# A change to a kernel

A Trainium2 kernel in raw Bass. Each change is traced through the code before it is run; then its result is given, and at the end why.

## The inputs

The reference program's inputs, by name, type and shape:

~~~text
x: float32 [8, 256, 256]
ctx_1024: float32 [8, 256, 256]
mask_BxS2_ff1: float32 [8, 256]
g_xattn: float32 [2]
g_ffn: float32 [2]
L0_ffn_Wg: float32 [256, 16]
L0_ffn_bg: float32 [16]
L0_ffn_W1: float32 [16, 256, 1024]
L0_ffn_b1: float32 [16, 1024]
L0_ffn_W2: float32 [16, 1024, 256]
L0_ffn_b2: float32 [16, 256]
L1_xattn_wq: float32 [256, 256]
L1_xattn_wk: float32 [256, 256]
L1_xattn_wv: float32 [256, 256]
L1_xattn_ln_gamma: float32 [256]
L1_xattn_ln_beta: float32 [256]
L1_xattn_dense_w: float32 [256, 256]
L1_xattn_dense_b: float32 [256]
L1_ffn_rn_g: float32 [256]
L1_ffn_rn_b: float32 [256]
L1_ffn_router_w: float32 [8, 256]
L1_ffn_router_b: float32 [8]
L1_ffn_ln_g: float32 [8, 256]
L1_ffn_ln_b: float32 [8, 256]
L1_ffn_w1: float32 [8, 256, 1024]
L1_ffn_b1: float32 [8, 1024]
L1_ffn_w2: float32 [8, 1024, 256]
L1_ffn_b2: float32 [8, 256]
~~~

## The kernel

This version passes the check below. Parts that the changes do not touch are left out, as marked.

~~~python
from contextlib import ExitStack
import numpy as np
import concourse.bass as bass
from concourse import mybir
F32, BF16, I32 = mybir.dt.float32, mybir.dt.bfloat16, mybir.dt.int32
ACT = mybir.ActivationFunctionType
ALU = mybir.AluOpType
AX = mybir.AxisListType
P = 128
B, S, D = 8, 256, 256
NT = B * S // P
H, DH = 16, 16
HU = 8
NU = 2 * B
# ... lines 15 to 19 left out
class Unit:
    def __init__(self, c, reg=None):
        self.c, self.reg = c, reg
    def __add__(self, d):
        return Unit(self.c + d, self.reg)
    def __sub__(self, d):
        return Unit(self.c - d, self.reg)
    def times(self, a, b=0):
        return a * self.c + b if self.reg is None else self.reg * (4 * a) + (a * self.c + b)
    def over4(self, a, b=0):
        return a * (self.c // 4) + b if self.reg is None else self.reg * a + (a * (self.c // 4) + b)
    def tile(self):
        return 2 * (self.c // 2) if self.reg is None else self.reg * 4 + 2 * (self.c // 2)
    def turn(self, m, a):
        k = a * (self.c // m + 1)
        return k if self.reg is None else self.reg * (a * (4 // m)) + k
    def mod(self, m):
        return self.c % m
    def valid(self):
        return self.reg is not None or 0 <= self.c < NU
    def prepared(self):
        return self.reg is not None or 0 <= self.c <= NU
TICKS = {}
def wait(e, sem, value):
    if not isinstance(value, int):
        e.wait_ge(sem, value)
        if e.engine in TICKS:
            e.sem_inc(TICKS[e.engine], 1)
    elif value > 0:
        e.wait_ge(sem, value)
LOOP_FROM, LOOPS = 3, 2
GROUPS = ((0, 2), (2, 4), (4, 8), (8, 12), (12, 16))
STATISTICS_AT = {-2: 1, 0: 2, 1: 3, 2: 4}
# ... lines 53 to 59 stand in the diff
        step(Unit(n))
    with e.Fori(0, LOOPS, 1) as i:
        for j in range(4):
            step(Unit(LOOP_FROM + j, i))
    for n in range(LOOP_FROM + 4 * LOOPS, last + 1):
        step(Unit(n))
def attention(nc, top, a, K):
    x_sb, ctx_sb, gates, identf = K["x"], K["ctx"], K["gates"], K["identf"]
    rows_ln, route = K["ln_b"], K["route"]
    x, ctx_in, g_x, g_f = a["x"], a["ctx_1024"], a["g_xattn"], a["g_ffn"]
    with ExitStack() as ctx:
        sb = lambda n, s, d: ctx.enter_context(nc.sbuf_tensor("a_" + n, s, d))
        ps = lambda n, s, d: ctx.enter_context(nc.psum_tensor(n, s, d))
        sem = top
        stats, mv, vare, mhalf, rstd, nmr = K["ln"]
# ... lines 75 to 96 left out
        M = ps("M", [P, 512], F32)
# ... lines 98 to 102 left out
        s_st, s_rs, s_dv = sem("s_st"), sem("s_rs"), sem("s_dv")
# ... lines 104 to 110 left out
        s_xw, s_zr, s_nm = sem("s_xw"), sem("s_zr"), sem("s_nm")
        lin = K["lin"]
# ... lines 113 to 115 left out
        logits = M[:, 0:NT * E0].rearrange("p (t e) -> p t e", e=E0)
        route.place_banks(xT_turned, logits)
        def sync(e):
            def load(dst, src, i, s):
                t0, t1 = GROUPS[i]
                e.dma_start(dst[:, t0:t1, :], src.rearrange("b (c p) d -> p (b c) d", p=P)[:, t0:t1, :]).then_inc(s[i], 16)
            load(x_sb, x, 0, s_x)
            load(ctx_sb, ctx_in, 0, s_cx)
            e.dma_start(gates[:, 0:2], g_x.rearrange("(a n) -> a n", a=1).to_broadcast([P, 2])).then_inc(s_g, 16)
            e.dma_start(gates[:, 4:6], g_f.rearrange("(a n) -> a n", a=1).to_broadcast([P, 2])).then_inc(s_g, 16)
# ... lines 126 to 165 left out
            e.wait_ge(s_q6[NU % 4], 96 * (NU // 4 + 1))
            e.wait_ge(s_zr, 1)
            clear_rows(e, K["y0"], K)
        def pool(e):
# ... lines 170 to 200 left out
            def rsqrt(g):
                sl = slice(*GROUPS[g])
                e.wait_ge(s_st, g + 1)
                e.tensor_tensor(rstd[:, sl], vare[:, sl], mhalf[:, sl], ALU.pow).then_inc(s_rs, 1)
# ... lines 205 to 208 left out
            def step(n):
# ... lines 210 to 214 left out
                first = n.reg is None and n.c < 0
# ... lines 216 to 239 left out
                if (n + 2).prepared() and not first:
                    copy_ctx(n + 3)
                if n.valid():
# ... lines 243 to 249 left out
                if n.reg is None and n.c in ROOT_AT:
                    rows_ln.root(e, ROOT_AT[n.c])
            over_units(e, step, -2, NU)
            e.memset(K["zeros"][:], 0.0).then_inc(s_zr, 1)
            e.memset(K["onesb"][:], 1.0).then_inc(s_zr, 1)
            e.memset(K["tri"][:], 1.0).then_inc(s_zr, 1)
            e.memset(K["onesf"][:], 1.0).then_inc(s_zr, 1)
            e.wait_ge(s_zr, 4)
# ... lines 258 to 263 stand in the diff
                wait(e, s_tt, (n - 2).times(1, 1))
                for c in range(2):
                    t = n.tile() + c
                    e.activation(qn[:, n.mod(2), c:c + 1, :], x_sb[:, bass.ds(t, 1), P * n.mod(2):P * n.mod(2) + P],
                                 ACT.Identity, bias=nmr[:, bass.ds(t, 1)], scale=rstd[:, bass.ds(t, 1)]).then_inc(s_qn, 1)
            def evac(m, g):
# ... lines 270 to 272 left out
                e.activation(ot[:], O[:, 0:S], ACT.Copy).then_inc(s_oe, 1)
# ... lines 274 to 278 left out
            def step(n):
                m, u = n - 2, n + 2
                first = n.reg is None and n.c < 0
                if first:
                    if n.c == -1:
                        e.wait_ge(s_nm, 2)
                    normalise(n + 3)
                if m.valid():
                    exps(m, 0)
                if n.reg is None and n.c == NU + 2:
                    route.keep_turned_scalar(e, 4)
                if (m - 1).valid():
                    evac(m - 1, 1)
                if u.prepared():
# ... lines 293 to 297 left out
                    e.activation(parts[:, u.mod(2), 0:6:5, :], M[:].rearrange("p (s t) -> p s t", s=2),
                                 ACT.Copy).then_inc(s_p1, 1)
# ... lines 300 to 303 left out
                if (n - 1).valid():
# ... lines 305 to 309 left out
                    e.activation(mts[:, w.mod(2)], MT, ACT.Copy).then_inc(s_mte, 1)
# ... lines 311 to 316 left out
                if n.reg is None and n.c in (1, 2):
                    e.wait_ge(s_nm, 2 * n.c + 1)
                if u.prepared() and not first and not (n.reg is None and n.c == 0):
                    normalise(n + 3)
            e.wait_ge(s_nm, 1)
# ... lines 322 to 324 left out
            e.activation(gates[:, 2:4], gates[:, 0:2], ACT.Tanh).then_inc(s_tg, 1)
            e.activation(gates[:, 6:8], gates[:, 4:6], ACT.Tanh).then_inc(s_tg, 1)
            over_units(e, step)
            route.keep_turned_scalar(e, 5)
        def vector(e):
            def shift(g):
                sl = slice(*GROUPS[g])
                e.wait_ge(s_rs, g + 1)
                e.scalar_tensor_tensor(nmr[:, sl], mv[:, sl, 0], -1.0, rstd[:, sl], ALU.mult, ALU.mult).then_inc(s_nm, 1)
            def statistics(g):
# ... lines 335 to 337 left out
                for t in range(t0, t1):
                    e.bn_stats(stats[:, t, :], x_sb[:, t, :]).then_inc(s_dv, 1)
                e.wait_ge(s_dv, t0 + t1)
                for t in range(t0, t1):
                    e.bn_aggr(mv[:, t, :], stats[:, t, :]).then_inc(s_dv, 1)
                e.wait_ge(s_dv, 2 * t1)
                e.tensor_scalar(vare[:, sl], mv[:, sl, 1], 1e-5, None, ALU.add).then_inc(s_st, 1)
                shift(g)
            statistics(0)
            def norm(m, g):
                tr = O[:, 0:S].rearrange("p (c h w) -> p c h w", c=2, w=32)
                wait(e, s_ot, m.times(2, g + 1))
                e.reciprocal(rz[:], tr[:, :, :, DH]).then_inc(s_xw, 1)
                wait(e, s_xw, m.times(4, 2 * g + 1))
                e.scalar_tensor_tensor(on[:].rearrange("p c (h d) -> p (c h) d", d=DH),
                                       O[:, 0:S].rearrange("p (a w) -> p a w", w=32)[:, :, 0:DH],
                                       gates[:, 2:3],
# ... lines 355 to 359 left out
                e.tensor_tensor(xs, xs, on[:], ALU.add).then_inc(s_xw, 1)
            def heads(n, a, b):
                for h in range(a, b):
                    wait(e, s_s1, n.times(HU, h + 1))
                    if h == 0:
                        wait(e, s_mp, (n - 2).times(4, 4))
                    e.tensor_reduce(nm[:, n.mod(2), h, :], S1[h % 2][:], axis=AX.X, op=ALU.max, negate=True
                                    ).then_inc(s_mx, 1)
            def step(n):
# ... lines 369 to 378 stand in the diff
                    e.tensor_tensor(res[:].rearrange("p (s t) -> p s t", s=2), M[:].rearrange("p (s t) -> p s t", s=2),
                                    parts[:, u.mod(2), 0:6:5, :], ALU.subtract).then_inc(s_r1, 1)
                if n.valid():
                    heads(n, 3, 4)
                if (m - 1).valid():
                    norm(m - 1, 1)
                if n.valid():
                    heads(n, 4, 8)
                if n.reg is None and n.c in STATISTICS_AT:
                    statistics(STATISTICS_AT[n.c])
                if n.reg is None and n.c <= 1:
# ... lines 390 to 413 stand in the diff
            e.wait_ge(s_cst, 18)
            def split_transposes(u):
                wait(e, s_qn, u.times(2, 2))
# ... lines 417 to 423 left out
            def max_transposes(m):
                wait(e, s_mp, m.times(4, 4))
                wait(e, s_r1, (m + 3).times(1, 1) if (m + 3).prepared() else NU + 1)
# ... lines 427 to 457 left out
            def values(m, g):
# ... lines 459 to 505 left out
            def router(step, u):
                if step == 0 and u == 1:
                    e.wait_ge(s_mx, HU * NU)
# ... lines 509 to 513 left out
                if step == 1 and u == 2:
                    e.wait_ge(s_mte, NU)
# ... lines 516 to 519 left out
            e.wait_ge(s_q6[NU % 4], 96 * (NU // 4 + 1))
        return Head(sync, tensor, scalar, vector, pool, None)
class Chain:
    def __init__(self, e, sem, count=0):
        self.e, self.sem, self.count = e, sem, count
# ... lines 525 to 528 left out
FF = 1024
NJ = FF // P
# ... lines 531 to 534 left out
SLOTS = PAIRS + E1 - 1
# ... lines 536 to 538 left out
        e.dma_start(table[i * 1024:(i + 1) * 1024, :].rearrange("(p c) d -> p c d", p=P),
                    K["zeros"][:].unsqueeze(1).to_broadcast([P, 8, D])).then_inc(K["s_zero"], 16)
        K["n_zero"] += 16
class RowNorm:
# ... lines 543 to 559 stand in the diff
        e.tensor_tensor(self.rstd[:, self.cols(g)], self.vare[:, self.cols(g)], self.mhalf[:, self.cols(g)],
                        ALU.pow).then_inc(self.s_rs, 1)
    def shift(self, e, g):
        e.wait_ge(self.s_rs, g + 1)
        e.scalar_tensor_tensor(self.nmr[:, self.cols(g)], self.mv[:, self.cols(g), 0], -1.0, self.rstd[:, self.cols(g)],
                               ALU.mult, ALU.mult).then_inc(self.s_nm, 1)
COPIED_BY_SCALAR = (4, 5, 7)
class Router:
    def __init__(self, sb, K):
        self.K = K
        self.wg, self.bg = sb("b_wg", [P, 2, E0], F32), sb("b_bg", [P, E0], F32)
        self.b1r, self.iw = sb("b_b1r", [P, P], F32), sb("b_iw", [P, E0], F32)
    def stage(self, sem, norm):
        self.norm = norm
# ... lines 574 to 581 stand in the diff
        e.dma_start(self.wg[:], a["L0_ffn_Wg"].rearrange("(k p) e -> p k e", p=P)).then_inc(self.s_par, 16)
        e.dma_start(self.bg[:], a["L0_ffn_bg"].rearrange("(o n) -> o n", o=1).to_broadcast([P, E0])).then_inc(self.s_par, 16)
        e.dma_start(self.b1r[:], a["L0_ffn_b1"].rearrange("e (j i) -> (e j) i", i=P)).then_inc(self.s_par, 16)
    def normalise(self, e, first, end):
        e.wait_ge(self.norm.s_nm, first // GT + 1)
        for t in range(first, end):
            e.tensor_scalar(self.xn[:, t, :], self.K["x"][:, t, :], self.norm.rstd[:, t:t + 1], self.norm.nmr[:, t:t + 1],
                            ALU.mult, ALU.add).then_inc(self.s_ln, 1)
    def normalise_scalar(self, e, first, end):
        e.wait_ge(self.norm.s_nm, first // GT + 1)
        for t in range(first, end):
            e.activation(self.xn[:, t, :], self.K["x"][:, t, :], ACT.Identity, bias=self.norm.nmr[:, t:t + 1],
                         scale=self.norm.rstd[:, t:t + 1]).then_inc(self.s_la, 1)
    def copied(self, e, u):
        if u in COPIED_BY_SCALAR:
            e.wait_ge(self.s_ta, COPIED_BY_SCALAR.index(u) + 1)
        else:
            e.wait_ge(self.s_te, u + 1 - sum(v < u for v in COPIED_BY_SCALAR))
    def turn(self, e, u):
# ... lines 601 to 605 left out
            self.copied(e, u - 2)
        for t in range(2):
            for k in range(2):
                i = e.transpose(self.T[u % 2][:, t, k, :], self.xn[:, 2 * u + t, P * k:P * k + P], self.K["identf"][:])
# ... lines 610 to 626 stand in the diff
    sh = [P, NT, ne]
    c(e.tensor_reduce(mx, lg, axis=AX.X, op=ALU.max))
    c(e.tensor_tensor(w, lg, mx.unsqueeze(2).to_broadcast(sh), ALU.is_equal))
    c(e.tensor_tensor(w, w, iw, ALU.mult))
# ... lines 631 to 635 left out
def prefix_counts(e, counts, oh, ne, tri, ones):
    i = e.matmul(counts.rearrange("p t e -> p (t e)"), tri[:], oh[:].rearrange("p t e -> p (t e)"),
                 start=True, stop=True)
    for t in range(NT - 1):
        n = NT - 1 - t
        i = e.matmul(counts[:, t + 1:NT, :], ones[:], oh[:, t:t + 1, :].to_broadcast([P, n, ne]),
# ... lines 642 to 650 stand in the diff
    return HP, [ps(f"Y{i}", [P, 512]) for i in (1, 0)][::-1], T
def expert_tiles(nc, sem, pre, K, tiles, rows_dram, y_dram, table, func, cols, load, load_small, side, head, banks):
    w1, w2, s_w1, s_w2, ready = K["w1"], K["w2"], K["s_w1"], K["s_w2"], K["w_ready"]
    WR = len(s_w1)
    GR, YR = 8, 4
    AHEAD = GR - 2
    with ExitStack() as ctx:
# ... lines 658 to 664 left out
        HP, Y, T = banks
        states = [t[:] for t in T] + [HP[i // 2][:, i % 2 * 4:i % 2 * 4 + 4, :].rearrange("p a b -> p (a b)") for i in range(4)]
        turned, product = [t[:, 0:D] for t in T], [HP[1][:, 4 * i:4 * i + 4, :].rearrange("p a b -> p (a b)") for i in range(2)]
        s_rw = [sem(f"{pre}rw{i}") for i in range(GR)]
        s_in = [sem(f"{pre}in{i}") for i in range(4)]
        s_b2 = [sem(f"{pre}b2{i}") for i in range(4)]
        s_st = [sem(f"{pre}st{i}") for i in range(YR)]
        s_t, s_te, s_hp, s_h, s_d, s_y = (sem(pre + n) for n in ("t", "te", "hp", "h", "d", "y"))
        def landed(n, ring):
            return 16 * (n // ring + 1)
        with nc.Block() as block:
            @block.sync
            def _(e):
                def small(n):
                    r = n % 4
                    wait(e, s_h, 2 * (n - 4) + 2)
                    wait(e, s_te, n - 3)
                    wait(e, s_y, n - 3)
                    load_small(e, Unit(n), col[:, r], s_in[r], b2b[:, r], s_b2[r])
                def weights(n, second):
                    if ready <= n < tiles:
                        if second:
                            load(e, Unit(n), 1, w2[:, n % WR], s_w2[n % WR], lambda: wait(e, s_d, n - WR + 1))
                        else:
                            load(e, Unit(n), 0, w1[:, n % WR], s_w1[n % WR], lambda: wait(e, s_hp, 2 * (n - WR) + 2))
# ... lines 690 to 695 stand in the diff
                    if n + 2 < tiles:
                        small(n + 2)
                e.wait_ge(s_h, 2 * tiles)
                for r in range(YR):
                    e.wait_ge(s_st[r], landed(tiles - 1 - (tiles - 1 - r) % YR, YR))
                side.load_rows(e)
            @block.tensor
            def _(e):
                def turn_rows(n):
                    wait(e, s_rw[n % GR], landed(n, GR))
                    wait(e, s_te, n - 1)
                    for k in range(2):
                        i = e.transpose(T[n % 2][:, P * k:P * k + P], rows[:, n % GR, P * k:P * k + P], K["identf"][:])
                    i.then_inc(s_t, 1)
                def up(n):
                    r = n % 2
                    wait(e, s_te, n + 1)
                    wait(e, s_w1[n % WR], landed(n, WR))
                    for j in range(NJ):
                        if j % 4 == 0:
                            wait(e, s_h, 2 * (n - 2) + j // 4 + 1)
                        for k in range(2):
                            i = e.matmul(HP[r][:, j, :], w1[:, n % WR, k, P * j:P * j + P], rT[:, r, k, :],
# ... lines 719 to 721 left out
                def down(n):
                    r = n % 2
                    wait(e, s_w2[n % WR], landed(n, WR))
# ... lines 725 to 762 left out
            def _(e):
                def evac(n):
# ... lines 765 to 767 left out
                    e.tensor_copy(rT[:, r].rearrange("p k t -> p (k t)"), T[r][:, 0:2 * P]).then_inc(s_te, 1)
                def out(n):
                    wait(e, s_d, n + 1)
                    wait(e, s_b2[n % 4], landed(n, 4))
                    if n >= YR:
                        e.wait_ge(s_st[n % YR], landed(n - YR, YR))
# ... lines 774 to 786 left out
            def _(e):
                def fetch(n):
                    r = n % GR
                    wait(e, s_t, n - GR + 1)
                    e.indirect_dma_start(rows[:, r], None, rows_dram, bass.IndirectOffsetOnAxis(ap=table[:, n, 0:1], axis=0),
                                         bounds_check=TOK - 1, oob_is_err=False).then_inc(s_rw[r], 16)
                def store(n):
                    wait(e, s_y, n + 1)
                    e.indirect_dma_start(y_dram, bass.IndirectOffsetOnAxis(ap=table[:, n, 1:2], axis=0), yo[:, n % YR],
                                         None, bounds_check=y_dram.shape[0] - 1, oob_is_err=False).then_inc(s_st[n % YR], 16)
# ... lines 797 to 806 left out
                for r in range(YR):
                    e.wait_ge(s_st[r], 16 * ((tiles - 1 - r) // YR + 1))
def top2_tiles(nc, sem, K, table, cols, load, load_small, out, s_gt, head, banks):
    w1, w2, s_w1, s_w2, ready = K["w1"], K["w2"], K["s_w1"], K["s_w2"], K["w_ready"]
    WR, tiles = len(s_w1), SLOTS
    GR, YR = 8, 4
    AHEAD = GR - 2
    with ExitStack() as ctx:
# ... lines 815 to 822 left out
        HP, Y, T = banks
        s_rw = [sem(f"e1_rw{i}") for i in range(GR)]
# ... lines 825 to 828 left out
        s_t, s_te, s_hp, s_h, s_d, s_b, s_y, s_z = (sem("e1_" + n) for n in ("t", "te", "hp", "h", "d", "b", "y", "z"))
        def landed(n, ring):
            return 16 * (n // ring + 1)
        with nc.Block() as block:
            @block.sync
            def _(e):
                def small(n):
                    r = n % 4
                    wait(e, s_h, 2 * (n - 4) + 2)
                    wait(e, s_te, n - 3)
                    wait(e, s_b, n - 3)
                    load_small(e, Unit(n), col[:, r], s_in[r], b2b[:, r], s_b2[r])
                def weights(n, second):
                    if ready <= n < tiles:
                        if second:
                            load(e, Unit(n), 1, w2[:, n % WR], s_w2[n % WR], lambda: wait(e, s_d, n - WR + 1))
                        else:
                            load(e, Unit(n), 0, w1[:, n % WR], s_w1[n % WR], lambda: wait(e, s_hp, 2 * (n - WR) + 2))
# ... lines 847 to 856 left out
            def _(e):
                def turn_rows(n):
                    wait(e, s_rw[n % GR], landed(n, GR))
                    wait(e, s_te, n - 1)
# ... lines 861 to 863 left out
                def up(n):
                    r = n % 2
                    wait(e, s_te, n + 1)
                    wait(e, s_w1[n % WR], landed(n, WR))
# ... lines 868 to 875 left out
                def down(n):
                    r = n % 2
                    wait(e, s_w2[n % WR], landed(n, WR))
# ... lines 879 to 908 left out
            def _(e):
                def evac(n):
# ... lines 911 to 917 left out
                    i.then_inc(s_te, 1)
# ... lines 919 to 938 left out
            def _(e):
                outs = out.rearrange("b s d -> (b s) d")
                by = lambda n, i: bass.IndirectOffsetOnAxis(ap=table[:, n, i:i + 1], axis=0)
                def fetch(n):
                    r = n % GR
                    wait(e, s_t, n - GR + 1)
                    e.indirect_dma_start(rows[:, r], None, K["rows"], by(n, 0), bounds_check=TOK - 1, oob_is_err=False
                                         ).then_inc(s_rw[r], 16)
# ... lines 947 to 971 left out
                for r in range(YR):
                    e.wait_ge(s_os[r], 16 * ((tiles - 1 - r) // YR + 1))
# ... lines 974 to 987 left out
def list_scaled(e, rhs, part, token_tile, s):
    if part is not None:
        e.activation(rhs[:, :, 1, :], rhs[:, :, 0, :], ACT.Copy, scale=part[:, 0:1]).then_inc(s, 1)
# ... lines 991 to 1008 left out
def switch_layer(nc, sem, a, K, before):
    gates, route = K["gates"], K["route"]
    with ExitStack() as ctx:
# ... lines 1012 to 1015 left out
        s_b1, s_rt, s_sc, s_sd = (sem("b_" + n) for n in ("b1", "rt", "sc", "scaled"))
        lin = K["lin"]
        lin.place(ctx, nc)
        with ExitStack() as c2:
            sb2 = lambda n, s, d: c2.enter_context(nc.sbuf_tensor("b_" + n, s, d))
# ... lines 1021 to 1029 left out
            banks = tile_banks(nc, c2, "e0_")
            HP, (L, C), TT = banks
# ... lines 1032 to 1038 left out
            def route_sync(e):
                before.sync(e)
                load = lambda n, second: load_w0(e, a, Unit(n), second, K["w2" if second else "w1"][:, n],
                                                 K["s_w2" if second else "s_w1"][n])
                def ready(g):
                    e.wait_ge(route.s_ln, min(GT * g + GT, LATE))
# ... lines 1045 to 1072 stand in the diff
                e.wait_ge(s_sc, 16 * (NT // GT))
                e.wait_ge(K["s_zero"], K["n_zero"])
                e.wait_ge(s_tab, 1)
            def stored(e):
                e.wait_ge(s_tab, 2)
            def route_tensor(e):
                before.tensor(e)
                lin.turn(e, IN_START, turned)
                route.multiply(e, 2)
                route.multiply(e, 3)
                lin.multiply(e, IN_START, products)
# ... lines 1084 to 1090 left out
                e.transpose(biases[:, 1, 0:ROWS], lin.crow[:], K["identf"][0:ROWS, 0:ROWS]).then_inc(s_b1, 1)
                lin.project(e, IN_FIRST, IN_ROUTING, turned, products)
                keep_clock(e, C[:], K, 2)
                e.wait_ge(s_r2, AT_OH)
                e.wait_ge(s_b1, 3)
                prefix_counts(e, Cv, oh, E0, K["tri"], K["onesb"]).then_inc(s_cn, 1)
                lin.project(e, IN_ROUTING, IN_GAP, turned, products)
# ... lines 1098 to 1100 left out
            def route_scalar(e):
                before.scalar(e)
                copy = lambda o, i: e.activation(o, i, ACT.Copy)
                lin.keep_turned(e, copy, IN_START, turned)
# ... lines 1105 to 1110 stand in the diff
                lin.keep_turned(e, copy, IN_FIRST, turned)
                e.wait_ge(s_r2, AT_EX)
                e.activation(ex[:], ex[:], ACT.Exp).then_inc(s_ex, 1)
                lin.keep_product(e, copy, IN_FIRST, products, lin.value)
                lin.keep_turned(e, copy, IN_ROUTING, turned)
                lin.keep_turned(e, copy, IN_ROUTING + 1, turned)
# ... lines 1117 to 1119 left out
                lin.keep_product(e, copy, IN_ROUTING, products, lin.value)
                lin.keep_product(e, copy, IN_ROUTING + 1, products, lin.value)
            def route_vector(e):
                before.vector(e)
                route.normalise(e, EARLY, LATE)
                route.keep_turned_vector(e, 6)
                e.wait_ge(route.s_l, NT // 2)
                c = Chain(e, s_r2)
                mx, wm, pos, keep, sl, g, se = (t1[:, i, :] for i in range(7))
                c(e.tensor_tensor(lg[:], route.logits, route.bg[:].unsqueeze(1).to_broadcast([P, NT, E0]), ALU.add))
# ... lines 1130 to 1145 left out
                c(e.scalar_tensor_tensor(gk[:], g, gates[:, 6:7], keep, ALU.mult, ALU.mult))
                e.wait_ge(s_cn, 2)
                list_table(c, e, table, L[:, 256:256 + 3 * E0], E0, lf, li[:], s_tab)
            def load(e, n, second, dst, s, free):
                free()
                load_w0(e, a, n, second, dst, s)
            def load_small(e, n, col, s_col, b2, s_b2):
# ... lines 1153 to 1159 stand in the diff
    else:
        src = a["L0_ffn_W1"].rearrange("e (k p) f -> p (e k) f", p=P)[:, bass.ds(n.times(2), 2), :]
    e.dma_start(dst, src).then_inc(s, 16)
EPS_K, EPS_LN = 1e-6, 1e-6
HW = P + HU
ROWS = NT + 4
class KeysValues:
    def __init__(self, a, sb, sem, K, rows):
        self.a, self.K, self.key = a, K, rows
        self.wkv = sb("c_wkv", [P, 2, 2 * D], F32)
        self.ctxT = sb("c_ctxT", [P, 2, 2, P], F32)
        self.wq = sb("c_wq", [P, 2, D], F32)
        self.wd = sb("c_wd", [P, 2, D], F32)
        self.gam, self.bet = sb("c_gam", [P, D], F32), sb("c_bet", [P, D], F32)
        self.db = sb("c_db", [1, D], F32)
        self.crow = sb("c_row", [ROWS, P], F32)
        self.ccol = sb("c_col", [P, ROWS], F32)
        self.values = K["ctx"][:].rearrange("p t d -> p (t d)")[:, 0:VSLOTS * VW].rearrange("p (t w) -> p t w", w=VW)
        self.s_wkv, self.s_w, self.n_w = sem("c_wkv"), sem("c_w"), 16 * 8
        self.s_y0 = [sem(f"c_y0{i}") for i in range(len(Y0_GROUPS))]
        self.s_kt, self.s_ke, self.s_kp, self.s_kr, self.s_kc = (sem("kv_" + n) for n in ("kt", "ke", "kp", "kr", "kc"))
        self.s_hm, self.s_et, self.s_eb = sem("kv_hm"), sem("kv_et"), sem("kv_eb")
        self.s_kg, self.s_cm, self.s_cw, self.s_kb, self.s_ks, self.s_kf, self.s_kz, self.s_kd = (
            sem("kv_" + n) for n in ("kg", "cm", "cw", "kb", "ks", "kf", "kz", "kd"))
    def stage(self):
        flat = self.K["w2"][:].rearrange("p n j d -> p (n j d)")
        flat = flat[:, 2 * NJ * D:4 * NJ * D]
        self.y0 = self.K["w1"][:, 0:2].rearrange("p n k f -> p (n k f)").rearrange("p (t d) -> p t d", d=D)
        self.staging = flat[:, 4 * P:4 * P + (IN_FIRST + 1) * VW].rearrange("p (t w) -> p t w", w=VW)
    def staged(self, t):
        return self.staging[:, t, 1:1 + D]
    def slot(self, t):
        return t if t < IN_START else t - 1 if t > IN_START else NT
# ... lines 1193 to 1201 left out
    def load(self, e):
        a, s = self.a, self.s_w
        half = lambda n: a["L1_xattn_" + n].rearrange("(k p) n -> p k n", p=P)
        row = lambda n: a["L1_xattn_" + n].rearrange("(o n) -> o n", o=1)
        e.dma_start(self.wq[:], half("wq")).then_inc(s, 16)
        e.dma_start(self.wd[:], half("dense_w")).then_inc(s, 16)
        e.dma_start(self.gam[:], row("ln_gamma").to_broadcast([P, D])).then_inc(s, 16)
        e.dma_start(self.bet[:], row("ln_beta").to_broadcast([P, D])).then_inc(s, 16)
        e.dma_start(self.db[:], row("dense_b")).then_inc(s, 16)
        e.dma_start(self.crow[0:NT, :], a["mask_BxS2_ff1"].rearrange("b (c p) -> (b c) p", p=P)).then_inc(s, 16)
        e.dma_start(self.crow[NT:NT + 2, :], a["L1_xattn_ln_gamma"].rearrange("(k p) -> k p", p=P)).then_inc(s, 16)
        e.dma_start(self.crow[NT + 2:ROWS, :], a["L1_xattn_ln_beta"].rearrange("(k p) -> k p", p=P)).then_inc(s, 16)
# ... lines 1214 to 1227 left out
    def state(self, e, b, bank, s):
        for h in range(2):
            for c in range(2):
                t = 2 * b + c
                i = e.matmul(bank[:, 0:P + 1] if h == 0 else bank[:, D:D + P + 1], self.key[:, t, P * h:P * h + P],
                             self.values[:, self.slot(t), (P + 1) * h:(P + 1) * h + P + 1], start=(c == 0), stop=(c == 1))
# ... lines 1234 to 1239 left out
    def tensor_tail(self, e, banks):
        e.wait_ge(self.s_kd, NT)
        for b in range(STATES_EARLY):
            self.state(e, b, banks[b], self.s_et)
    def vector_tail(self, e, banks):
        e.wait_ge(self.s_hm, 5)
        for b in range(STATES_EARLY):
            e.wait_ge(self.s_et, b + 1)
            self.block_diagonal(e, b, banks[b], self.s_eb)
    def place(self, ctx, nc):
        sb = lambda n, s: ctx.enter_context(nc.sbuf_tensor("kv_" + n, s, F32))
        self.st, self.mv, self.rs = sb("st", [P, 2, 2, 6]), sb("mv", [P, 2, 2, 2]), sb("rs", [P, 2, 2])
        self.tk = sb("tk", [P, 2, 2 * D])
# ... lines 1253 to 1262 stand in the diff
            for i, (t0, t1) in enumerate(GROUPS):
                if t0 <= t < t1:
                    e.wait_ge(arrived[i], 16)
        for k in range(2):
            i = e.transpose(turned[t % 2][:, P * k:P * k + P], self.K["ctx"][:, t, P * k:P * k + P], self.K["identf"][:])
        i.then_inc(self.s_kt, 1)
    def multiply(self, e, t, product):
        e.wait_ge(self.s_wkv, 32)
        e.wait_ge(self.s_ke, t + 1)
        wait(e, self.s_kr, t - 1)
# ... lines 1273 to 1275 left out
    def project(self, e, first, end, turned, product, arrived=None):
        self.turn(e, first, turned, arrived)
        for t in range(first, end):
            if t + 1 < end:
                self.turn(e, t + 1, turned, arrived)
            self.multiply(e, t, product)
    def keep_turned(self, e, copy, t, turned):
        e.wait_ge(self.s_kt, t + 1)
        wait(e, self.s_kp, t - 1)
        copy(self.ctxT[:, t % 2].rearrange("p k t -> p (k t)"), turned[t % 2]).then_inc(self.s_ke, 1)
    def keep_product(self, e, copy, t, product, value):
        e.wait_ge(self.s_kp, t + 1)
        copy(self.key[:, t, :], product[t % 2][:, 0:D])
        copy(value(t), product[t % 2][:, D:2 * D]).then_inc(self.s_kr, 1)
    def keep(self, e, copy, first, end, turned, product, value):
        self.keep_turned(e, copy, first, turned)
        for t in range(first, end):
            if t + 1 < end:
                self.keep_turned(e, copy, t + 1, turned)
# ... lines 1295 to 1311 left out
    def tensor_free(self, e, tiles):
        e.wait_ge(self.s_ke, tiles)
        e.wait_ge(self.s_kr, tiles)
    def scalar(self, e, t):
        e.wait_ge(self.s_kb, 4 * t + 4)
        wait(e, self.s_kf, 5 * (t - 1))
        e.activation(self.rs[:, t % 2, :], self.mv[:, t % 2, :, 1], ACT.Sqrt, bias=self.eps[:]).then_inc(self.s_ks, 1)
# ... lines 1319 to 1332 left out
    def moments(self, e, t):
        r = t % 2
        e.wait_ge(self.s_kr, t + 1)
        for i, raw in enumerate((self.key[:, t, :], self.value(t))):
            e.bn_stats(self.st[:, r, i, :], raw).then_inc(self.s_kb, 1)
        e.wait_ge(self.s_kb, 4 * t + 2)
        for i in range(2):
            e.bn_aggr(self.mv[:, r, i, :], self.st[:, r, i, :]).then_inc(self.s_kb, 1)
# ... lines 1341 to 1354 left out
    def vector_head(self, e):
        e.wait_ge(self.s_w, self.n_w)
        e.wait_ge(self.s_kc, 2)
# ... lines 1358 to 1366 left out
    def pool(self, e, n):
        if n == 0:
            e.wait_ge(self.s_kr, NT)
# ... lines 1370 to 1391 left out
def linear_attention(nc, sem, a, K, out):
    x_sb, gates, lin = K["x"], K["gates"], K["lin"]
    wq, wd, db, gam, bet = lin.wq, lin.wd, lin.db, lin.gam, lin.bet
    with ExitStack() as ctx:
# ... lines 1396 to 1400 left out
        xT = sb("xT", [P, 2, 2, P])
# ... lines 1402 to 1418 left out
        flat = nc.dram_tensor("c_flat", [B, H, S, DH], F32, kind="Internal").ap()
# ... lines 1420 to 1422 left out
        UB, DNB = ([ps(f"{n}{i}") for i in range(2)] for n in ("U", "DN"))
        U, DN = ([v[:, 0:D] for v in ring] for ring in (UB, DNB))
        banks = DNB
# ... lines 1426 to 1440 left out
        with nc.Block() as block:
            @block.sync
            def _(e):
# ... lines 1444 to 1466 left out
                store_rows(e, out.rearrange("b s d -> (b s) d"), x_sb, K["s_kept"], ready=lambda g: e.wait_ge(s_x2, GT * g + GT))
                store_rows(e, K["rows"], z, K["s_kept"], ready=lambda g: e.wait_ge(s_zz, GT * g + GT))
# ... lines 1469 to 1512 left out
            def _(e):
# ... lines 1514 to 1573 left out
                def logits(t):
# ... lines 1575 to 1604 left out
            def _(e):
                e.wait_ge(s_cst, 4)
                def move_x(t):
                    e.wait_ge(s_tx, t + 1)
                    wait(e, s_u, t - 1)
                    e.activation(xT[:, t % 2].rearrange("p k t -> p (k t)"), TX[:, 0:D], ACT.Copy).then_inc(s_xe, 1)
                def apply(t):
                    e.wait_ge(s_rc, t + 1)
                    wait(e, s_qt, t - 1)
                    e.activation(qh[:, t % 2, :], U[t % 2], ACT.Copy, scale=rs[:, t % 2]).then_inc(s_ap, 1)
# ... lines 1615 to 1621 left out
                def root(t):
                    e.wait_ge(s_vq, t + 1)
                    e.activation(rs[:, t % 2], rs[:, t % 2], ACT.Sqrt, bias=eps[:, 0:1]).then_inc(s_sq, 1)
# ... lines 1625 to 1627 left out
                def move_out(t):
                    e.wait_ge(s_ot, t + 1)
                    wait(e, s_dd, t - 1)
                    e.activation(aT[:, t % 2].rearrange("p k t -> p (k t)"), OT[:, 0:D], ACT.Copy).then_inc(s_oe, 1)
                def apply_out(t):
                    e.wait_ge(s_r2, t + 1)
                    wait(e, s_x2, t - 1)
                    e.activation(dn[:, t % 2, :], DN[t % 2], ACT.Copy, scale=rs2[:, t % 2]).then_inc(s_dn, 1)
# ... lines 1636 to 1638 left out
                def move_z(t):
                    e.wait_ge(s_zt, t + 1)
                    wait(e, s_lg, t - 3)
                    e.activation(zT[:, t % 4].rearrange("p k t -> p (k t)"), ZT[t % 2], ACT.Copy).then_inc(s_ze, 1)
                for i in range(END):
# ... lines 1644 to 1657 left out
                    if i == 2:
                        e.wait_ge(s_cl, 1)
                        e.activation(colT[:], params, ACT.Copy).then_inc(s_cl, 1)
# ... lines 1661 to 1665 left out
            def _(e):
# ... lines 1667 to 1675 left out
                def measure_x(t):
                    e.wait_ge(s_ad, t + 1)
                    e.bn_stats(st[:, t % 4, 0, :], x_sb[:, t, :]).then_inc(s_bn, 1)
                def measure(t):
                    r = t % 2
                    e.wait_ge(s_u, t + 1)
                    e.bn_stats(st[:, t % 4, 1, :], U[r]).then_inc(s_bn, 1)
                    first = 4 * t + 1 + min(2, NT - t)
                    e.wait_ge(s_bn, first - 1)
                    e.bn_aggr(mvx[:, r, :], st[:, t % 4, 0, :]).then_inc(s_bn, 1)
                    e.wait_ge(s_bn, first)
                    e.bn_aggr(mvu[:, r, :], st[:, t % 4, 1, :]).then_inc(s_bn, 1)
                    e.wait_ge(s_bn, first + 2)
# ... lines 1689 to 1708 left out
                def measure_out(t):
                    e.wait_ge(s_dd, t + 1)
                    e.bn_stats(st2[:, t % 2, :], DN[t % 2]).then_inc(s_d2, 1)
                    e.wait_ge(s_d2, 2 * t + 1)
                    e.bn_aggr(mv2[:, t % 2, :], st2[:, t % 2, :]).then_inc(s_d2, 1)
                for w in (gam, bet):
                    e.tensor_scalar(w[:], w[:], gates[:, 3:4], None, ALU.mult).then_inc(s_gb, 1)
                def measure_z(t):
                    e.wait_ge(s_x2, t + 1)
                    e.bn_stats(std[:, t, :], x_sb[:, t, :]).then_inc(s_ds, 1)
                    e.wait_ge(s_ds, 2 * t + 1)
                    e.bn_aggr(mvd[:, t, :], std[:, t, :]).then_inc(s_ds, 1)
                def normalise(t):
                    e.wait_ge(s_rz, t + 1)
                    e.reciprocal(rd[:, t], rd[:, t]).then_inc(s_zi, 1)
                    e.wait_ge(s_zi, t + 1)
                    e.tensor_scalar(z[:, t, :], x_sb[:, t, :], mvd[:, t, 0:1], rd[:, t], ALU.subtract, ALU.mult).then_inc(s_zz, 1)
# ... lines 1726 to 1757 left out
def top2_layer(nc, sem, a, K, out):
    x_sb, gates = K["x"], K["gates"]
    par, lg = K["top"]["par"], K["top"]["lg"]
    with ExitStack() as ctx:
# ... lines 1762 to 1770 left out
        def load(e, n, second, dst, s, free):
            x, new = entry(e, n, 0, E1 - 1), entry(e, n, 1, 1)
            if second:
                src = a["L1_ffn_w2"].rearrange("e (j p) d -> p (e j) d", p=P)[:, bass.ds(x * NJ, NJ), :]
            else:
                src = a["L1_ffn_w1"].rearrange("e (k p) f -> p (e k) f", p=P)[:, bass.ds(x * 2, 2), :]
            free()
            e.dma_start(dst, src, **({} if n.reg is None and n.c < 2 else {"cond": new})).then_inc(s, 16)
# ... lines 1779 to 1782 left out
        with ExitStack() as c2:
            sb2 = lambda n, s, d=F32: c2.enter_context(nc.sbuf_tensor("d_" + n, s, d))
            w, iw, cb = (sb2(n, [P, NT, E1]) for n in ("w", "iw", "cb"))
            ohs, w2 = sb2("ohs", [P, 2, NT, E1]), sb2("w2", [P, 2, NT, E1])
# ... lines 1787 to 1805 left out
            banks = tile_banks(nc, c2, "e1_")
# ... lines 1807 to 1813 left out
            def route_sync(e):
# ... lines 1815 to 1821 left out
            def route_pool(e):
# ... lines 1823 to 1834 left out
                e.wait_ge(K["s_kept"], 32 * (NT // GT))
                e.wait_ge(s_tab, 1)
            def stored(e):
                e.wait_ge(s_tab, 3)
            def route_tensor(e):
# ... lines 1840 to 1852 left out
            def route_scalar(e):
# ... lines 1854 to 1860 left out
                e.activation(gT[:], G[0:2 * NT, 0:P], ACT.Copy).then_inc(s_gc, 1)
            def route_vector(e):
# ... lines 1863 to 1916 left out
            top2_tiles(nc, sem, K, table, N_COL, load, load_small, out, s_gt,
                       Head(route_sync, route_tensor, route_scalar, route_vector, route_pool, stored, route_gates), banks)
def expert_weights(nc, sem, pre, K, tiles):
    ctx = ExitStack()
    K["w1"] = ctx.enter_context(nc.sbuf_tensor(pre + "up", [P, tiles, 2, FF], F32))
    K["w2"] = ctx.enter_context(nc.sbuf_tensor(pre + "down", [P, tiles, NJ, D], F32))
    K["s_w1"] = [sem(f"{pre}up{i}") for i in range(tiles)]
    K["s_w2"] = [sem(f"{pre}down{i}") for i in range(tiles)]
    K["w_ready"] = 0
    return ctx
class Phase:
    def __init__(self, nc):
        self.nc, self.held = nc, []
# ... lines 1930 to 1938 left out
def program(nc, a, out):
    with ExitStack() as ctx:
        sb = lambda n, s, d: ctx.enter_context(nc.sbuf_tensor(n, s, d))
        sem = lambda n: ctx.enter_context(nc.semaphore(n))
        K = {"x": sb("x_sb", [P, NT + 2, D], F32), "ctx": sb("ctx_sb", [P, NT + 2, D], F32),
             "gates": sb("gates", [P, 8], F32)}
# ... lines 1945 to 1954 left out
        K["rows"] = nc.dram_tensor("rows", [TOK, D], F32, kind="Internal").ap()
# ... lines 1956 to 1963 left out
        K["lin"] = KeysValues(a, sb, sem, K, rows)
# ... lines 1965 to 1997 left out
~~~

## The check

Each version is built for the chip and then run in the instruction-level simulator with its race detector on. The run must end, and the outputs must be finite and agree with the reference within bounds. A version can fail by a data race, a semaphore race, a deadlock, NaN or inf, wrong values, a read of memory that it has not written, or a refusal by the build. The simulator fills memory that was never written with NaN and refuses most reads of bytes that still belong to an earlier tile. The race detector takes semaphore waits and drains, with what follows from them, as order. Queue order serves between TensorE's matmuls and transposes, except in the row-tile case below; on another engine it does not order a compute instruction's write after an earlier compute instruction's read, whatever the distance. It also counts as data races, when nothing orders them, two engines on one PSUM bank and 32-partition quadrant, reads included; two matmuls from different row tiles of one tiling mode into one bank and quadrant; and two Pool instructions in which different Q7 cores both read or both write the same 16 partitions, the cores being counted from each operand's start partition. A wait on an engine's compute instruction covers its earlier compute instructions. Most reads of SBUF or PSUM bytes last written under another tensor's name are refused, padding included.

## Change 1, to the kernel above

~~~diff
--- before.py
+++ after.py
@@ -53,7 +53,7 @@
 PROJECT_AT = {-2: (0, 2), -1: (2, 7), 0: (7, 9), 1: (9, 10)}
 IN_START, IN_FIRST, IN_ROUTING, IN_GAP = 10, 11, 12, 14
 GT = 4
-MEASURE_AT, ROOT_AT = {13: 0, 14: 1, 15: 2}, {14: 0, 15: 1, 16: 2}
+ROOT_AT = {13: 0, 14: 1}
 EARLY = 3 * GT
 def over_units(e, step, first=-2, last=NU + 2):
     for n in range(first, LOOP_FROM):
@@ -258,6 +258,7 @@
             e.affine_select(out=K["tri"][:], in_=K["tri"][:], compare_op=ALU.is_gt, fill=0.0, base=0,
                             pattern=[[1, P]], channel_multiplier=-1).then_inc(s_zr, 1)
             e.wait_ge(s_zr, 5)
+            rows_ln.root(e, 2)
             rows_ln.root(e, 3)
         def scalar(e):
             def normalise(n):
@@ -369,10 +370,12 @@
                 m, u = n - 2, n + 2
                 if (m - 1).valid():
                     norm(m - 1, 0)
-                if n.reg is None and n.c == NU + 1:
-                    route.keep_turned_vector(e, 1)
                 if n.valid():
-                    heads(n, 0, 3)
+                    heads(n, 0, 2)
+                if n.reg is None:
+                    rows_ahead(n.c)
+                if n.valid():
+                    heads(n, 2, 3)
                 if u.prepared():
                     wait(e, s_p1, u.times(1, 1))
                     wait(e, s_p3, (u - 1).times(2, 2))
@@ -390,24 +393,39 @@
                     e.memset(k6[KR:KM, n.c + 2].rearrange("p h t -> p (h t)").bitcast(F32), BF16_ONES).then_inc(s_ones, 1)
                 if n.reg is None and n.c == 2:
                     e.wait_ge(s_tg, 2)
-                if n.reg is None and n.c == NU - 1:
-                    rows_ln.shift(e, 0)
-                    route.normalise(e, 0, GT)
-                if n.reg is None and n.c in MEASURE_AT:
-                    g = MEASURE_AT[n.c]
-                    e.wait_ge(s_xw, 4 * 4 * (g + 1))
-                    rows_ln.variances(e, g)
                 if n.reg is None and n.c == NU:
                     route.keep_turned_vector(e, 0)
-                    rows_ln.shift(e, 1)
-                    route.normalise(e, GT, 2 * GT)
-                    rows_ln.shift(e, 2)
-                    route.normalise(e, 2 * GT, EARLY)
                 if n.reg is None and n.c == NU + 1:
                     route.keep_turned_vector(e, 2)
                     route.keep_turned_vector(e, 3)
+            def rows_ahead(c):
+                if c == NU - 5:
+                    e.wait_ge(s_xw, 16)
+                    rows_ln.take(e, 0, GT)
+                if c == NU - 4:
+                    e.wait_ge(s_xw, 32)
+                    rows_ln.variances(e, 0)
+                    rows_ln.take(e, GT, GT + 2)
+                if c == NU - 3:
+                    rows_ln.take(e, GT + 2, 2 * GT)
+                    rows_ln.variances(e, 1)
+                if c == NU - 2:
+                    rows_ln.shift(e, 0)
+                    route.normalise(e, 0, GT)
+                if c == NU - 1:
+                    rows_ln.shift(e, 1)
+                    route.normalise(e, GT, 2 * GT)
+                if c == NU:
+                    e.wait_ge(s_xw, 48)
+                    rows_ln.take(e, 2 * GT, EARLY)
+                    rows_ln.variances(e, 2)
+                if c == NU + 1:
+                    route.keep_turned_vector(e, 1)
+                    rows_ln.shift(e, 2)
+                    route.normalise(e, 2 * GT, EARLY)
             over_units(e, step)
             e.wait_ge(s_xw, 4 * NU)
+            rows_ln.take(e, EARLY, NT)
             rows_ln.variances(e, 3)
             rows_ln.shift(e, 3)
         def tensor(e):
@@ -543,17 +561,18 @@
     def __init__(self, sem, name, x_sb, tmp, eps=1e-5):
         self.stats, self.mv, self.vare, self.mhalf, self.rstd, self.nmr = tmp
         self.x, self.eps = x_sb, eps
-        self.s_st, self.s_var, self.s_rs, self.s_nm = (sem(name + n) for n in ("_stats", "_var", "_rstd", "_nmr"))
+        self.s_st, self.s_mv, self.s_var, self.s_rs, self.s_nm = (
+            sem(name + n) for n in ("_stats", "_mv", "_var", "_rstd", "_nmr"))
     def cols(self, g):
         return slice(GT * g, GT * g + GT)
+    def take(self, e, first, end):
+        for t in range(first, end):
+            e.bn_stats(self.stats[:, t, :], self.x[:, t, :]).then_inc(self.s_st, 1)
     def variances(self, e, g):
-        tiles = range(GT * g, GT * g + GT)
-        for t in tiles:
-            e.bn_stats(self.stats[:, t, :], self.x[:, t, :]).then_inc(self.s_st, 1)
-        e.wait_ge(self.s_st, 2 * GT * g + GT)
-        for t in tiles:
-            e.bn_aggr(self.mv[:, t, :], self.stats[:, t, :]).then_inc(self.s_st, 1)
-        e.wait_ge(self.s_st, 2 * GT * g + 2 * GT)
+        e.wait_ge(self.s_st, GT * g + GT)
+        for t in range(GT * g, GT * g + GT):
+            e.bn_aggr(self.mv[:, t, :], self.stats[:, t, :]).then_inc(self.s_mv, 1)
+        e.wait_ge(self.s_mv, GT * g + GT)
         e.tensor_scalar(self.vare[:, self.cols(g)], self.mv[:, self.cols(g), 1], self.eps, None, ALU.add).then_inc(self.s_var, 1)
     def root(self, e, g):
         e.wait_ge(self.s_var, g + 1)
@@ -574,8 +593,8 @@
         self.s_par, self.s_ln, self.s_la, self.s_t, self.s_te, self.s_ta, self.s_l = (
             sem("b_" + n) for n in ("par", "ln", "lnact", "t", "te", "ta", "l"))
         flat = self.K["w1"][:].rearrange("p n k f -> p n (k f)")
-        self.xn = flat[:, 0:2, :].rearrange("p n (t d) -> p (n t) d", d=D)
-        self.xT = flat[:, 2:4, :].rearrange("p n (u a b t) -> p (n u) a b t", a=2, b=2, t=P)
+        self.xn = flat[:, 2:4, :].rearrange("p n (t d) -> p (n t) d", d=D)
+        self.xT = flat[:, 1, :].rearrange("p (u a b t) -> p u a b t", a=2, b=2, t=P)
     def place_banks(self, T, logits):
         self.T, self.logits = T, logits
     def load(self, e, a):
@@ -610,17 +629,19 @@
         i.then_inc(self.s_t, 1)
     def keep_turned_vector(self, e, u):
         e.wait_ge(self.s_t, u + 1)
-        e.tensor_copy(self.xT[:, u], self.T[u % 2]).then_inc(self.s_te, 1)
+        wait(e, self.s_l, u - 3)
+        e.tensor_copy(self.xT[:, u % 4], self.T[u % 2]).then_inc(self.s_te, 1)
     def keep_turned_scalar(self, e, u):
         e.wait_ge(self.s_t, u + 1)
-        e.activation(self.xT[:, u], self.T[u % 2], ACT.Copy).then_inc(self.s_ta, 1)
+        wait(e, self.s_l, u - 3)
+        e.activation(self.xT[:, u % 4], self.T[u % 2], ACT.Copy).then_inc(self.s_ta, 1)
     def multiply(self, e, u):
         if u == 0:
             e.wait_ge(self.s_par, 48)
         self.copied(e, u)
         for t in range(2):
             for k in range(2):
-                i = e.matmul(self.logits[:, 2 * u + t, :], self.xT[:, u, t, k, :], self.wg[:, k, :], start=(k == 0), stop=(k == 1))
+                i = e.matmul(self.logits[:, 2 * u + t, :], self.xT[:, u % 4, t, k, :], self.wg[:, k, :], start=(k == 0), stop=(k == 1))
         i.then_inc(self.s_l, 1)
 LATE = NT - 2
 def first_max(c, e, lg, ne, mx, w, wm, oh, iw):
@@ -642,9 +663,9 @@
                      start=False, stop=True, skip_group_check=True)
     return i
 class Head:
-    def __init__(self, sync, tensor, scalar, vector, pool, stored, gates=None):
+    def __init__(self, sync, tensor, scalar, vector, pool, stored, gates=None, late=None):
         self.sync, self.tensor, self.scalar, self.vector, self.pool = sync, tensor, scalar, vector, pool
-        self.stored, self.gates = stored, gates
+        self.stored, self.gates, self.late = stored, gates, late
 def tile_banks(nc, ctx, pre):
     ps = lambda n, s: ctx.enter_context(nc.psum_tensor(pre + n, s, F32))
     HP, T = [ps(f"HP{i}", [P, NJ, P]) for i in range(2)], [ps(f"T{i}", [P, 512]) for i in range(2)]
@@ -690,6 +711,8 @@
                 head.sync(e)
                 small(0)
                 small(1)
+                e.wait_ge(s_rw[1], 16)
+                head.late(e)
                 for n in range(tiles):
                     weights(n + (WR - 1), False)
                     weights(n + (WR - 2), True)
@@ -1045,28 +1068,30 @@
                     if g == 3:
                         e.wait_ge(route.s_la, NT - LATE)
                 store_rows(e, K["rows"], route.xn, s_sc, range(3), ready)
+                load(0, 0)
                 load(0, 1)
                 load(1, 1)
                 store_rows(e, K["rows"], route.xn, s_sc, (3,), ready)
+                e.wait_ge(route.s_l, NT // 2)
+                load(1, 0)
+                e.wait_ge(s_b1, 2)
+            def late(e):
+                load = lambda n, second: load_w0(e, a, Unit(n), second, K["w2" if second else "w1"][:, n],
+                                                 K["s_w2" if second else "s_w1"][n])
                 e.wait_ge(route.s_t, NT // 2)
                 e.wait_ge(s_sc, 16 * (NT // GT))
-                load(0, 0)
-                load(1, 0)
-                e.wait_ge(route.s_l, NT // 2)
                 load(2, 0)
                 e.wait_ge(lin.s_kc, 2)
                 load(2, 1)
                 load(3, 0)
                 load(3, 1)
-                e.wait_ge(s_b1, 2)
             def route_pool(e):
                 before.pool(e)
                 e.iota(route.iw[:], pattern=[[-1, E0]], base=E0, channel_multiplier=0,
                        allow_small_or_imprecise_dtypes=True).then_inc(s_io, 1)
                 e.wait_ge(route.s_l, NT // 2)
                 number_rows(e, place, part, ttile, 0, s_io)
-                e.wait_ge(lin.s_kr, IN_FIRST)
-                lin.unstage(e)
+                lin.constants(e)
                 e.wait_ge(s_io, N_IO)
                 e.wait_ge(s_rt, 1)
                 list_scaled(e, rhs, None, ttile[:], s_sd)
@@ -1105,6 +1130,8 @@
                 lin.keep_product(e, copy, IN_START, products, lin.staged)
                 route.normalise_scalar(e, LATE, NT)
                 route.keep_turned_scalar(e, 7)
+                e.wait_ge(lin.s_kr, IN_FIRST)
+                lin.unstage(e)
                 e.wait_ge(s_b1, 1)
                 e.activation(b1T[:], biases[:, 0, :], ACT.Copy).then_inc(s_b1, 1)
                 e.activation(lin.ccol[:], biases[:, 1, 0:ROWS], ACT.Copy).then_inc(s_b1, 1)
@@ -1153,7 +1180,7 @@
                 e.dma_start(col, b1T[:, bass.ds(n.times(NJ), NJ)]).then_inc(s_col, 16)
                 e.dma_start(b2, a["L0_ffn_b2"][bass.ds(n.times(1), 1), :].to_broadcast([P, D])).then_inc(s_b2, 16)
             expert_tiles(nc, sem, "e0_", K, E0, K["rows"], K["y0"], table, ACT.Relu, NJ, load, load_small, lin,
-                         Head(route_sync, route_tensor, route_scalar, route_vector, route_pool, stored), banks)
+                         Head(route_sync, route_tensor, route_scalar, route_vector, route_pool, stored, late=late), banks)
 def load_w0(e, a, n, second, dst, s):
     if second:
         src = a["L0_ffn_W2"].rearrange("e (j p) d -> p (e j) d", p=P)[:, bass.ds(n.times(NJ), NJ), :]
@@ -1253,10 +1280,12 @@
         self.ones = sb("ones", [P, P])
         self.mean, self.eps = sb("mean", [P, 6]), sb("eps", [P, 1])
     def unstage(self, e):
+        copy = lambda o, i: e.activation(o, i, ACT.Copy)
+        copy(self.values[:, 0:IN_START, 1:1 + D], self.staging[:, 0:IN_START, 1:1 + D]).then_inc(self.s_kc, 1)
+        copy(self.values[:, NT, 1:1 + D], self.staging[:, IN_START, 1:1 + D]).then_inc(self.s_kc, 1)
+    def constants(self, e):
         e.memset(self.ones[:], 1.0 / D).then_inc(self.s_kg, 1)
         e.memset(self.eps[:], EPS_LN).then_inc(self.s_kg, 1)
-        e.tensor_copy(self.values[:, 0:IN_START, 1:1 + D], self.staging[:, 0:IN_START, 1:1 + D]).then_inc(self.s_kc, 1)
-        e.tensor_copy(self.values[:, NT, 1:1 + D], self.staging[:, IN_START, 1:1 + D]).then_inc(self.s_kc, 1)
     def turn(self, e, t, turned, arrived=None):
         e.wait_ge(self.s_ke, t)
         if arrived is not None:
~~~

### Trace

1. Hunks in order.
 - `MEASURE_AT` goes and `ROOT_AT` becomes {13: 0, 14: 1}; Pool issues root 2 just before root 3.
 - Vector `step`: heads split 0-2 and 2-3 around a new `rows_ahead`, which holds the statistics, shifts, normalises and `keep_turned_vector(1)`.
 - `RowNorm`: `take` split off `variances`; `s_mv` added.
 - `Router`: `xn` moves to w1 slots 2-3 and `xT` to slot 1 as a ring of 4, with new `s_l` waits.
 - `Head` gets `late`; sync waits `s_rw[1]` and calls it after `small(1)`.
 - `route_sync`: loads reordered.
 - `unstage` moves from Pool to Scalar; Pool keeps `constants`.

2. Which steps run `rows_ahead`? `LOOP_FROM + 4 * LOOPS` = 11, so steps 3..10 lie in the loop and 11..18 are unrolled. The first branch, `NU - 5` = 11, has `reg` None. All seven branches (11..17) are reached once.

3. Row statistics against attention's writes to x.
 - One `norm(m, g)` adds 2 to `s_xw`, so a unit adds 4. Unit m covers tiles 2*(m//2) and the next, half the columns.
 - Tiles 0-3 need units 0-3, count 16; step 11 waits 16.
 - Tiles 4-5 are taken at step 12 after the wait for 32, and tiles 6-7 at step 13 under the same wait.
 - Tiles 8-11 need 48, waited at step 16. Tiles 12-15 need 64, waited as `4 * NU`.
 - At step 16 the queue has already issued `norm(13, 0)`, so no such wait needs a later Vector instruction.

4. Counts inside `RowNorm`. `take` adds 4, 2, 2, 4, 4, making 16. `variances(0)` waits 4, `variances(1)` 8 after tiles 6-7, `variances(2)` 12, `variances(3)` 16. `s_mv` waits are 4, 8, 12, 16. Each wait covers the writes read next, which the Trainium skill's VectorE page requires, since its DRAIN does not make a same-engine read-after-write safe.

5. May these statistics overwrite attention's own, if the buffers are shared? Attention read group 0 for units 0-3 and group 1 for units 4-7. Scalar's `s_qn` leads to Tensor's transposes and `s_s1`, on which Vector waits in `heads`. At steps 12 and 13 those reads are ordered. Group 2 (units 8-11) is rewritten at step 16, also after them. Pool's root follows `s_var`, so it inherits this.

6. Does root or shift form a cycle?
 - Root 0 at Pool step 13 waits `s_var` 1 from Vector step 12; root 1 at step 14 waits on step 13. That is the old lag of one step.
 - `shift(0)` at Vector step 14 waits root 0 at the end of Pool step 13; `shift(1)` at step 15 waits Pool step 14. This is tighter than before. A cycle would need Pool step 13 to wait on Vector step 14; its waits are left out.
 - Root 2 follows memsets needing nothing from Vector and waits `s_var` 3 from Vector step 16; `shift(2)` comes at step 17. No cycle in the printed lines.

7. Late normalise of tiles 8-11. They now arrive at step 17, after `keep_turned_vector(1)`. Could `turn(4)`, which reads tiles 8-9, block Tensor first? `turn(4)` calls `copied(2)`, which needs `keep_turned_vector(2)` at the end of Vector step 17. That already follows the normalise, so the new order adds nothing.

8. Ring `xT`. Slot 1 holds 2048 floats, four units of 512. Unit u reuses the slot of u-4, whose multiply makes `s_l` u-3.
 - u=3 waits 0, u=4 waits 1, u=6 waits 3, u=7 waits 4. All match.
 - Unit 6: `multiply(2)` precedes the dependent work in `route_tensor`.
 - Unit 7: Scalar has just finished `keep_product(IN_START)`, whose product Tensor issues after `multiply(3)`.
 - Unit 4: Scalar at step 18 needs `multiply(0)` before its `evac(15, 1)`. If Tensor placed `multiply(0)` behind unit 15's last transpose, this would hang. The placement is left out. `router` at step 1 waits `s_mte` NU, and `max_transposes` waits on `s_r1`, consistent with the logits in M being taken up then. Nothing printed shows the cycle, so this remains a residual risk.

9. Weight loads over routing data.
 - `load(0, 0)` writes slot 0, which `xn` and `xT` no longer use.
 - `load(1, 0)` writes slot 1 after `s_l` 8, the last read of `xT`.
 - `load(2, 0)` and `load(3, 0)` overwrite `xn` after `s_t` 8 and `s_sc` 64: all transposes and all four stores.
 - `load(2, 1)` and `load(3, 1)` wait `s_kc` 2, the staging reads.
 - An attention tenant of slots 2-3 before step 14 cannot be seen in printed lines.

10. `late`. `s_rw[1]` reaches 16 by fetch 1 alone: fetch 9 waits `s_t` 2, which follows Tensor's own wait for fetch 1, so no second increment can meet this wait. Fetch 1 needs `s_sc` and `s_zero`, whose stores precede `late` on sync, and `s_tab`, which Vector raises in `list_table`. Tiles 0 and 1 have both weights and small loads already. `small(0)` reads `b1T` after `s_b1` 2, still last in `route_sync`. Only `expert_tiles` calls `late`, with `late=late` given.

11. `unstage` on Scalar. Its `s_kr` 11 is completed by its own `keep_product(IN_START)`. The values have width 258; slots 0-9 end at float 2580, inside ctx tile 10, already turned. Slot 16 spans 4128-4386 in ctx tiles 16-17, and `copy_ctx(17)` on Pool may have read there. Is that read ordered? `normalise_scalar` waits `s_nm` 4, from Vector's `shift(3)`, which waits Pool's root 3, later than every attention instruction on Pool. Ordered.

12. Readers that relied on the old Pool `s_kc`. `vector_head` waits `s_kc` 2, which formerly also covered Pool's `ones` and `eps` memsets. Does Scalar's `bias=self.eps[:]` lose its order? Pool issues `constants` before `list_scaled`; Tensor's list product reads that result, and Vector's `list_table` reads the product before `moments` raises `s_kb`, on which Scalar waits. The chain holds. Pool's writes of values wait `s_kr` 16; Scalar's own `keep_product` increments for tiles 11-13 come after `unstage`, and later tiles follow these. `constants` waits `s_l` 8, so attention's freed memory is no longer read.

13. Legality. The copies are fp32 SBUF to SBUF on Scalar, [P, 10, 256] and [P, 256], both legal. SBUF does not grow. Semaphores grow by one per `RowNorm`; the total cannot be formed.

14. Forecast: no printed line leads to a failure. The riskiest new access is Scalar's write of values slot 16 over ctx padding, closed by `e.wait_ge(self.norm.s_nm, first // GT + 1)`. The main remaining risk is a hang through the new `s_l` wait before `evac(15, 1)`, or through the tighter shift waits. A pass is expected.

Verdict before the run: it passes the check (chance of passing: 80 in 100).

### Result

The version passed the check. It also gave the right result on a Trainium2 chip.

## Why change 1 passed

A near version deadlocked:

~~~text
DeadlockException: Deadlock detected!
simulate(): machine quiescent with 56 timeline(s) still parked — deadlock:
  core 0 I-2146: parked on SemWait { wait: SyncWait { sync_type: semaphore, id: 190, ant_name: Some("s_n"), wait_mode: sem_ge_imm, wait_value: Some(30), wait_reg: None }, receive_overhead_ns: 29 }
  core 0 I-340: parked on SemWait { wait: SyncWait { sync_type: semaphore, id: 139, ant_name: Some("b_ln"), wait_mode: sem_ge_imm, wait_value: Some(12), wait_reg: None }, receive_overhead_ns: 0 }
[cut]
~~~

From that version to this one:

~~~diff
--- before.py
+++ after.py
@@ -54,5 +54,5 @@
 IN_START, IN_FIRST, IN_ROUTING, IN_GAP = 10, 11, 12, 14
 GT = 4
-ROOT_AT = {13: 0, 14: 1, 17: 2}
+ROOT_AT = {13: 0, 14: 1}
 EARLY = 3 * GT
 def over_units(e, step, first=-2, last=NU + 2):
@@ -259,4 +259,5 @@
                             pattern=[[1, P]], channel_multiplier=-1).then_inc(s_zr, 1)
             e.wait_ge(s_zr, 5)
+            rows_ln.root(e, 2)
             rows_ln.root(e, 3)
         def scalar(e):
~~~

The near version breaks at root 2. Vector's `shift(2)` at step 17 waits `s_rs` 3, and Pool must supply that without waiting on anything later in Vector.

Pool runs `over_units(e, step, -2, NU)`, so its last step is 16, while Vector goes on to `NU + 2` = 18. The near version kept `17: 2` in `ROOT_AT`, a step Pool never executes. Root 2 is therefore never issued, and `s_rs` stays at 2. Pool reaches `rows_ln.root(e, 3)`, which waits `s_var` 4. That increment comes from `variances(3)`, behind `shift(2)` on Vector, which closes the cycle.

The message fits. The parked wait on `b_ln` for 12 matches `ready(2)`, `min(GT * g + GT, LATE)` = 12. It needs `route.normalise(e, 2 * GT, EARLY)`, which stands right behind `shift(2)`. The `s_n` wait for 30 is probably a downstream victim; its line is left out and the message is cut.

The passing version issues `rows_ln.root(e, 2)` after Pool's steps and before root 3. It waits `s_var` 3 from `variances(2)` at Vector step 16, so no cycle remains. The deciding rule, from the code and the message, is that a wait is met only if its increment is issued and does not itself depend on that wait.

The trace in hindsight. Step 6 decided the case: it put root 2 behind Pool's memsets and paired `s_var` 3 from step 16 with `shift(2)` at step 17. It did not say that Pool's steps stop at `NU`, the reason that root 2 cannot be keyed to step 17. The pass settles, for this version, the doubts of steps 6 and 8: no wait of Pool up to root 0 or root 1 depends on the shift it releases, and the new `s_l` wait ahead of `evac(15, 1)` does not hang. It also settles, for the simulator's checks, step 9's possible tenant of slots 2-3. The correct chip run is separate evidence of right values there. Steps 5, 6, 8, 9, 11 and 12 leaned partly on left-out lines.

To carry over. When an action keyed to a step number moves to a later step, check that the engine issuing it still runs that step, since engines here have different last steps. Then check that its increment is issued ahead of any wait depending on the consumer it releases.
